# A change to a kernel

A Trainium2 kernel in Tile. Each change is traced through the code before it is run; then its result is given, and at the end why.

## The inputs

The reference program's inputs, by name, type and shape:

~~~text
x: float32 [8, 512, 512]
ctx_2048: float32 [8, 64, 512]
mask_BxS2_ik0: int32 [8, 64]
g_xattn: float32 [1]
g_ffn: float32 [1]
L0_xattn_Wq: float32 [512, 512]
L0_xattn_bq: float32 [512]
L0_xattn_Wk: float32 [512, 512]
L0_xattn_bk: float32 [512]
L0_xattn_Wv: float32 [512, 512]
L0_xattn_bv: float32 [512]
L0_xattn_Wo: float32 [512, 512]
L0_xattn_bo: float32 [512]
L0_xattn_ln_gamma: float32 [512]
L0_xattn_ln_beta: float32 [512]
L0_xattn_residual_scale: float32 []
L0_ffn_gate_w: float32 [2048, 512]
L0_ffn_gate_b: float32 [2048]
L0_ffn_val_w: float32 [2048, 512]
L0_ffn_val_b: float32 [2048]
L0_ffn_out_w: float32 [512, 2048]
L0_ffn_out_b: float32 [512]
~~~

## The kernel

This version passes the check below. Parts that the changes do not touch are left out, as marked.

~~~python
import math
from contextlib import ExitStack
import concourse.bass as bass
import concourse.tile as tile
from concourse import mybir
from concourse.masks import make_identity
from concourse._compat import with_exitstack
F32 = mybir.dt.float32
BF16 = mybir.dt.bfloat16
I32 = mybir.dt.int32
U8 = mybir.dt.uint8
AF = mybir.ActivationFunctionType
ALU = mybir.AluOpType
AX = mybir.AxisListType
P = 128
# ... lines 16 to 22 left out
def common_path(
# ... lines 24 to 43 left out
    val_w: bass.AP,
# ... lines 45 to 48 left out
):
    nc = tc.nc
    NT, D = x.shape
    T, B = mask.shape
    S = NT // B
    F = gate_w.shape[1]
    NH = 16
    HD = D // NH
    DC = D // P
    FC = F // P
    ST = S // P
    CT = B * T // P
    NW = 512
    ROWS = 32
    rsqrt_hd = 1.0 / max(math.sqrt(HD), 1e-8)
    assert D == NW and HD == 32 and T == 64 and DC == 4 and ST == 4 and F == 4 * NW
# ... lines 65 to 77 left out
    const = ctx.enter_context(tc.tile_pool(name="const", bufs=1))
    xpool = ctx.enter_context(tc.tile_pool(name="xpool", bufs=1))
    work = ctx.enter_context(tc.tile_pool(name="work", bufs=1))
    psum = ctx.enter_context(tc.tile_pool(name="psum", bufs=4, space=bass.MemoryType.PSUM))
    psum4 = ctx.enter_context(tc.tile_pool(name="psum4", bufs=4, space=bass.MemoryType.PSUM))
    dram = ctx.enter_context(tc.tile_pool(name="dram", bufs=2, space=bass.MemoryType.DRAM))
    def bank():
        return psum.tile([P, NW], F32, tag="bank", name="bank")
# ... lines 86 to 89 left out
    ones = const.tile([P, P], F32, name="ones")
    nc.gpsimd.memset(ones, 1.0)
    mhalf = const.tile([P, ST], F32, name="mhalf")
    nc.gpsimd.memset(mhalf, -0.5)
    magic = const.tile([P, 1], F32, name="magic")
    nc.gpsimd.memset(magic, MAGIC)
    nmagic = const.tile([P, 1], F32, name="nmagic")
    nc.gpsimd.memset(nmagic, -MAGIC)
    kT = const.tile([P, DC, B * T], F32, name="kT")
    vtok = const.tile([P, CT, D], F32, name="vtok")
    vx = [const.tile([P, DC, 2, HD], F32, name=f"vx{i}") for i in range(2)]
    wo_sb = const.tile([P, DC, D], F32, name="wo_sb")
    cT_in = [work.tile([P, B * T], F32, tag="prob", name="cT_in", bufs=4) for _ in range(DC)]
    wk_sb = [work.tile([P, D], F32, tag="cT", name="wk_sb", bufs=DC) for _ in range(DC)]
    wv_sb = wo_sb
    bv_bc = work.tile([P, 2, S], F32, tag="R", name="bv_bc", bufs=1)[:, 0, :]
    for c in range(DC):
        nc.sync.dma_start(out=cT_in[c], in_=cxT[c * P : (c + 1) * P, :])
        nc.sync.dma_start(out=wk_sb[c], in_=wk[c * P : (c + 1) * P, :])
# ... lines 109 to 119 stand in the diff
    scal = const.tile([P, 3], F32, name="scal")
    for i, v in enumerate((g_xattn, g_ffn, rs_in)):
        bcast(v, scal[:, i : i + 1])
    nc.sync.dma_start(out=wv_sb, in_=wv.rearrange("(c p) o -> p c o", p=P))
    bcast(bv, bv_bc)
    wq_sb = const.tile([P, DC, D], F32, name="wq_sb")
    nc.sync.dma_start(out=wq_sb, in_=wq.rearrange("(c p) o -> p c o", p=P))
    bq_sb = const.tile([P, DC], F32, name="bq_sb")
    nc.sync.dma_start(out=bq_sb, in_=bq)
    gam_bc = const.tile([P, D], F32, name="gam_bc")
    bcast(ln_gamma, gam_bc)
    bet_bc = const.tile([P, D], F32, name="bet_bc")
    bcast(ln_beta, bet_bc)
    bo_bc = const.tile([P, D], F32, name="bo_bc")
    ob_bc = const.tile([P, D], F32, name="ob_bc")
    esc = const.tile([P, B], F32, name="esc")
    esh = const.tile([P, B], F32, name="esh")
    attend_f = const.tile([P, B], F32, name="attend_f")
    most = const.tile([P, B], F32, name="most")
    def constants():
        nc.vector.tensor_copy(attend_f, mask_i)
        nc.vector.tensor_scalar(attend_f, attend_f, 0.5, None, ALU.is_gt)
        nc.vector.tensor_scalar(esc, attend_f, rsqrt_hd, None, ALU.mult)
        nc.vector.tensor_scalar(esh, attend_f, 50.0, -50.0, ALU.mult, ALU.add)
        nc.scalar.activation(tg, scal[:, 0:2], AF.Tanh)
        nc.vector.tensor_scalar(rs[:, 0:1], scal[:, 2:3], 0.0, RES_SCALE_MAX, ALU.max, ALU.min)
        nc.vector.tensor_tensor(rs[:, 1:2], rs[:, 0:1], rs[:, 0:1], ALU.mult)
        nc.vector.tensor_scalar(gam_bc, gam_bc, tg[:, 0:1], None, ALU.mult)
        nc.vector.tensor_scalar(bet_bc, bet_bc, tg[:, 0:1], None, ALU.mult)
    def sum_bounds():
        ps = bank()
        nc.tensor.matmul(ps[:, 0:B], ones, attend_f, start=True, stop=True)
        nc.vector.tensor_scalar(most, ps[:, 0:B], 0.5, 1e21, ALU.is_lt, ALU.mult)
        nc.vector.tensor_scalar(most, most, 1e9, None, ALU.add)
    tg = const.tile([P, 2], F32, name="tg")
    rs = const.tile([P, 2], F32, name="rs")
    mvall = const.tile([P, B * ST, 2], F32, name="mvall")
    ksum = const.tile([P, DC], F32, name="ksum")
    nok = const.tile([P, B], F32, name="nok")
    def rsqrt(dst, var, n=1):
# ... lines 160 to 175 stand in the diff
            hs = work.tile([P, D], F32, tag="hs", name="hs", bufs=2)
            nc.vector.tensor_scalar(
                hs, src, mv[:, t, 0:1], rstd[:, t : t + 1], ALU.subtract, ALU.mult
            )
# ... lines 180 to 185 stand in the diff
            hs = st_[b, "hs", t]
            ps = bank()
            for c in range(DC):
                nc.tensor.transpose(ps[:, c * P : (c + 1) * P], hs[:, c * P : (c + 1) * P], ident)
            nc.scalar.copy(
# ... lines 191 to 196 stand in the diff
            nc.tensor.matmul(
                ps, wq_sb[:, c, o * P : (o + 1) * P], hT[:, c, :],
                start=(c == 0), stop=(c == DC - 1),
            )
        qT = work.tile([P, S], F32, tag="qT", name="qT", bufs=DC)
        nc.scalar.activation(qT, ps, AF.Identity, bias=bq_sb[:, o : o + 1])
        st_[b, "qT", o] = qT
    def pair_up(b):
        src = vtok[(b % 2) * T : (b % 2 + 1) * T, b // 2, :].rearrange(
            "p (a e j r d) -> p e r a j d", e=2, j=2, r=2, d=HD
        )
        for q in range(2):
            dst = vx[b % 2][q * T : (q + 1) * T].rearrange("p (a e) j d -> p e a j d", e=2)
            for e in range(2):
                nc.gpsimd.tensor_copy(dst[:, e], src[:, e, q ^ e])
    def scores(b, a, pool, tag, prpool=work, prtag="prob"):
        banks = [pool.tile([P, NW], F32, tag=tag, name=tag) for _ in range(4)]
        for e in range(2):
            o = 2 * a + e
            for r, ps in enumerate(banks):
                rows = slice(r * HD, (r + 1) * HD)
                q = r % 2 ^ e
                nc.tensor.matmul(
                    ps[q * T : (q + 1) * T, :],
                    kT[rows, o, b * T : (b + 1) * T], st_[b, "qT", o][rows, :],
                    start=True, stop=True,
                )
        prs = []
        for ps in banks:
            pr = prpool.tile([P, S], F32, tag=prtag, name=prtag, bufs=4)
            nc.scalar.activation(
                pr, ps, AF.Exp, scale=esc[:, b : b + 1], bias=esh[:, b : b + 1]
            )
            prs.append(pr)
        st_[b, "pr", a] = prs
    def sums(b, a):
        banks = bank(), bank()
        for q, ps in enumerate(banks):
            for r, pr in enumerate(st_[b, "pr", a]):
                rows = slice(q * T, (q + 1) * T)
                nc.tensor.matmul(
                    ps[r * HD : (r + 1) * HD, :], ones[rows, :HD], pr[rows, :],
                    start=True, stop=True,
                )
        den = work.tile([P, 2, S], F32, tag="den", name="den", bufs=1)
        for q, ps in enumerate(banks):
            nc.scalar.copy(den[:, q, :], ps)
        rows = dram.tile([4, 2 * S], F32, tag="rows", name="rows")
        nc.sync.dma_start(out=rows, in_=den[0:P:HD].rearrange("r q n -> r (q n)"))
        dense = work.tile([P, S // 16], F32, tag="dense", name="dense", bufs=2)
        nc.sync.dma_start(out=dense, in_=rows.rearrange("r (c n) -> (r c) n", n=S // 16))
        st_[b, "dense", a] = dense
    def spread(b, a):
        if a == 0:
            st_[b, "rden"] = work.tile([P, 2, S // 16], F32, tag="rden", name="rden", bufs=2)
        rden = st_[b, "rden"][:, a, :]
        nc.vector.reciprocal(rden, st_[b, "dense", a])
        over = dram.tile([4, 2, S], F32, tag="over", name="over")
        nc.sync.dma_start(
            out=over.rearrange("r q s -> r (q s)").rearrange("r (c n) -> (r c) n", n=S // 16),
            in_=rden,
        )
        R = work.tile([P, 2, S], F32, tag="R", name="R", bufs=1)
        for r in range(4):
            nc.sync.dma_start(
                out=R[r * HD : (r + 1) * HD], in_=over[r].partition_broadcast(HD)
            )
        st_[b, "R", a] = R
    def values(b, a):
        prs, R = st_[b, "pr", a], st_[b, "R", a]
        banks = bank(), bank()
        for e in range(2):
            for r in range(4):
                q = r % 2 ^ e
                rows = slice(q * T, (q + 1) * T)
                nc.tensor.matmul(
                    banks[q][r * HD : (r + 1) * HD, :],
                    vx[b % 2][rows, 2 * a + e, r // 2, :], prs[r][rows, :],
                    start=True, stop=True,
                )
        for q, ps in enumerate(banks):
            cT = work.tile([P, S], F32, tag="cT", name="cT", bufs=DC)
            nc.vector.tensor_tensor(cT, ps, R[:, q, :], ALU.mult)
            st_[b, "cT", 2 * a + q] = cT
# ... lines 281 to 287 left out
    def project_out(b, t):
        mv = mvall[:, b * ST + t, :]
        ps = bank()
        for c in range(DC):
            nc.tensor.matmul(
                ps, st_[b, "cT", c][:, t * P : (t + 1) * P], wo_sb[:, c, :],
                start=(c == 0), stop=(c == DC - 1),
            )
        if t == 0:
            st_[b, "d"] = work.tile([P, ST, D], F32, tag="d", name="d")
        d = st_[b, "d"][:, t, :]
        nc.vector.tensor_tensor(d, ps, bo_bc, ALU.add)
        st = work.tile([P, 6], F32, tag="lnd_st", name="lnd_st", bufs=2)
        nc.vector.bn_stats(st, d)
        nc.vector.bn_aggr(mv, st)
        nc.vector.scalar_tensor_tensor(d, d, mv[:, 0:1], gam_bc, ALU.subtract, ALU.mult)
    def add_delta(b):
        a = work.tile([P, ST], F32, tag="lnd_a", name="lnd_a", bufs=2)
        nc.vector.tensor_scalar(
            a, mvall[:, b * ST : (b + 1) * ST, 1], rs[:, 1:2], None, ALU.mult
        )
        rsqrt(a, a, ST)
        nc.vector.tensor_scalar(a, a, rs[:, 0:1], None, ALU.mult)
        for t in range(ST):
            xs = xt[b * ST + t]
            nc.vector.scalar_tensor_tensor(
                xs, st_[b, "d"][:, t, :], a[:, t : t + 1], xs, ALU.mult, ALU.add
            )
    def verdict():
        chk = work.tile([P, 4], F32, tag="chk", name="chk")
        ok = work.tile([P, B], F32, tag="chk_n", name="chk_n")
        nc.vector.tensor_scalar(ok, nok, DC * 16 - 0.5, None, ALU.is_gt)
        nc.vector.tensor_reduce(chk[:, 0:1], ok, AX.X, ALU.min)
        for i, t in enumerate((mvall.rearrange("p t s -> p (t s)"), ksum)):
            fin = work.tile([P, t.shape[1]], F32, tag=f"fin{i}", name=f"fin{i}")
            nc.vector.tensor_scalar(fin, t, 0.0, 0.0, ALU.mult, ALU.is_equal)
            nc.vector.tensor_reduce(chk[:, i + 1 : i + 2], fin, AX.X, ALU.min)
        nc.vector.tensor_reduce(chk[:, 3:4], chk[:, 0:3], AX.X, ALU.add)
        nc.vector.tensor_scalar(chk[:, 3:4], chk[:, 3:4], 2.5, None, ALU.is_lt)
        ps = bank()
        nc.tensor.matmul(ps[:, 0:1], ones, chk[:, 3:4], start=True, stop=True)
        nc.vector.tensor_copy(bad, ps[:, 0:1])
    FP8 = mybir.dt.float8e4
    weights = {}
    gw = const.tile([P, 3], F32, name="gw")
    unit = const.tile([P, 3], F32, name="unit")
    for name, chunks in (("gate", DC), ("val", DC), ("out", FC)):
        weights[name] = const.tile([P, chunks, F * DC // chunks], FP8, name=f"{name}_tern")
    def ternary_load(name, w, chunks):
        per = chunks // DC
        part = []
        for q in range(DC):
            raw = stage.tile([P, F], F32, tag="wraw", name="wraw", bufs=DC)
            nc.sync.dma_start(
                out=raw.rearrange("p (c n) -> p c n", c=per),
                in_=w[q * per * P : (q + 1) * per * P, :].rearrange("(c p) n -> p c n", p=P),
            )
            part.append(raw)
        acc = stage.tile([P, DC], F32, tag="acc", name="acc", bufs=2)
        half = stage.tile([P, 3], F32, tag="half", name="half", bufs=2)
        st_[name] = part, half, acc
    def magnitude(name, q):
        part, _, acc = st_[name]
        junk = stage.tile([P, F], FP8, tag="junk", name="junk")
        nc.scalar.activation(
            junk, part[q], AF.Abs, accum_out=acc[:, q : q + 1], saturate=False
        )
    def mean(i, name):
        _, half, acc = st_[name]
        tot = stage.tile([P, 1], F32, tag="tot", name="tot", bufs=2)
        nc.vector.tensor_reduce(tot, acc, AX.X, ALU.add)
        ps = bank()
        nc.tensor.matmul(ps[:, 0:1], ones, tot, start=True, stop=True)
        g = gw[:, i : i + 1]
        nc.vector.tensor_scalar(g, ps[:, 0:1], 1.0 / (F * D), 1e-5, ALU.mult, ALU.max)
        nc.vector.tensor_scalar(half[:, 0:1], g, 0.5, None, ALU.mult)
        nc.vector.tensor_scalar(half[:, 1:2], g, -0.5, None, ALU.mult)
        nc.vector.reciprocal(half[:, 2:3], g)
    def ternary(name, q, rounded):
        part, half, _ = st_[name]
        flat = weights[name].rearrange("p c n -> p (c n)").rearrange("p (q m) -> p q m", q=DC)
        if rounded:
            w = part[q]
            nc.scalar.activation(w, w, AF.Identity, scale=half[:, 2:3], bias=magic)
            nc.scalar.activation(flat[:, q, :], w, AF.Sign, bias=nmagic, saturate=False)
            return
        neg = stage.tile([P, F], BF16, tag="wneg", name="wneg")
        nc.vector.tensor_scalar(neg, part[q], half[:, 1:2], None, ALU.is_lt)
        nc.vector.scalar_tensor_tensor(
            flat[:, q, :], part[q], half[:, 0:1], neg, ALU.is_gt, ALU.subtract, saturate=False
        )
    brow = const.tile([4 * ROWS, 2, NW], BF16, name="brow")
    def bias_load():
        bt = stage.tile([P, 2 * NW], F32, tag="bt", name="bt")
        nc.sync.dma_start(out=bt, in_=gv_rows)
        st_["bt"] = bt
    def bias_rows():
        bt = st_["bt"]
        rg = stage.tile([P, 1], F32, tag="rg", name="rg")
        m3 = stage.tile([P, 3], F32, tag="m3", name="m3")
        for r in range(4):
            rows = slice(r * ROWS, (r + 1) * ROWS)
            nc.vector.reciprocal(rg[rows, :], gw[rows, r % 2 : r % 2 + 1])
# ... lines 391 to 398 left out
        for i in range(3):
            bp = stage.tile([P, 2 * NW], BF16, tag="wneg", name="bp")
# ... lines 401 to 410 left out
    nc.gpsimd.memset(u, 0.0)
    def ffn_stats(b, step):
        if step == 0:
            mv = fp.tile([P, ST, 2], F32, tag="ln2_mv", name="ln2_mv", bufs=2)
            rstd = fp.tile([P, ST], F32, tag="ln2_r", name="ln2_r", bufs=2)
            nm = fp.tile([P, ST], F32, tag="ln2_n", name="ln2_n", bufs=2)
            gx = fp.tile([P, ST], F32, tag="x_g", name="x_g", bufs=2)
            st_[b, "ln2"] = mv, rstd, nm, gx
        mv, rstd, nm, gx = st_[b, "ln2"]
        if step < 2:
            for i in range(2 * step, 2 * step + 2):
                st = fp.tile([P, 6], F32, tag="ln2_st", name="ln2_st", bufs=2)
                nc.vector.bn_stats(st, xt[b * ST + i])
                nc.vector.bn_aggr(mv[:, i, :], st)
            if step:
                nc.vector.tensor_scalar(nm, mv[:, :, 0], -1.0, None, ALU.mult)
                rsqrt(rstd, mv[:, :, 1], ST)
            return
# ... lines 429 to 435 stand in the diff
            return
        if step < 5:
            for i in range(2 * step - 6, 2 * step - 4):
                nc.vector.tensor_reduce(
                    gx[:, i : i + 1], st_[b, "h2", i], AX.X, ALU.max, apply_absolute_value=True
                )
            return
        nc.vector.tensor_tensor(gx, gx, rstd, ALU.mult)
        nc.vector.tensor_scalar(gx, gx, 1e-5, 1.0 / QMAX, ALU.max, ALU.mult)
        s = fp.tile([P, ST], F32, tag="x_s", name="x_s", bufs=2)
        nc.vector.reciprocal(s, gx)
        nc.vector.tensor_tensor(rstd, rstd, s, ALU.mult)
        sgv = fp.tile([P, 2, ST], F32, tag="sgv", name="sgv", bufs=2)
        for i in range(2):
            nc.vector.tensor_scalar(sgv[:, i, :], gx, unit[:, i : i + 1], None, ALU.mult)
        ub = fp.tile([P, ST, 3], BF16, tag="ub", name="ub", bufs=2)
        ur = fp.tile([P, ST], F32, tag="ur", name="ur", bufs=2)
        nc.vector.tensor_copy(ub[:, :, 0], s)
        nc.vector.tensor_tensor(ur, s, ub[:, :, 0], ALU.subtract)
        nc.vector.tensor_copy(ub[:, :, 1], ur)
        nc.vector.tensor_tensor(ub[:, :, 2], ur, ub[:, :, 1], ALU.subtract)
        for r in range(4):
            nc.gpsimd.tensor_copy(
                u[:, :, r * ROWS : r * ROWS + 9].rearrange("p g (j i) -> p g j i", i=3),
                ub.unsqueeze(3).to_broadcast([P, ST, 3, 3]),
            )
        uT = fp.tile([P, ST, P], BF16, tag="uT", name="uT", bufs=2)
        nc.sync.dma_start_transpose(out=uT, in_=u.rearrange("p g k -> p (g k)"))
        st_[b, "in"] = rstd, sgv, uT
    def ffn_in(b, i):
        h2, s = st_[b, "h2", i], st_[b, "in"][0]
        nc.scalar.activation(h2, h2, AF.Identity, scale=s[:, i : i + 1], bias=magic)
        xq = fp.tile([P, D], BF16, tag="xq", name="xq", bufs=2)
        nc.vector.tensor_scalar(xq, h2, MAGIC, None, ALU.subtract)
        xqT = fp.tile([P, DC, P], BF16, tag="xqT", name="xqT", bufs=2)
# ... lines 471 to 482 stand in the diff
        for r, ps in enumerate(four):
            cols = slice((2 * jj + r // 2) * NW, (2 * jj + r // 2 + 1) * NW)
            w = weights["val" if r % 2 else "gate"]
            for c in range(DC):
                nc.tensor.matmul(
                    ps, xqT[:, c, :], w[:, c, cols], start=False, stop=(c == DC - 1)
                )
        for k in range(2):
            cols = slice((2 * jj + k) * NW, (2 * jj + k + 1) * NW)
            gate = fp.tile([P, NW], F32, tag="gate", name="gate", bufs=3)
            nc.scalar.activation(gate, four[2 * k], AF.Silu, scale=sgv[:, 0, i : i + 1])
            nc.vector.scalar_tensor_tensor(
                h[:, cols], four[2 * k + 1], sgv[:, 1, i : i + 1], gate, ALU.mult, ALU.mult
            )
    def ffn_quant(b, i):
        h = st_[b, "h", i]
        gx = fp.tile([P, 1], F32, tag="h_g", name="h_g", bufs=4)
        nc.vector.tensor_reduce(gx, h, AX.X, ALU.max, apply_absolute_value=True)
        nc.vector.tensor_scalar(gx, gx, 1e-5, 1.0 / QMAX, ALU.max, ALU.mult)
        s = fp.tile([P, 1], F32, tag="h_s", name="h_s", bufs=4)
        nc.vector.reciprocal(s, gx)
        so = fp.tile([P, 1], F32, tag="so", name="so", bufs=4)
        nc.gpsimd.tensor_tensor(so, gx, unit[:, 2:3], ALU.mult)
        st_[b, "so", i] = so
        st_[b, "h_s", i] = s
    def ffn_quant2(b, i):
        h, s = st_[b, "h", i], st_[b, "h_s", i]
        for half in range(2):
            cols = slice(half * F // 2, (half + 1) * F // 2)
# ... lines 512 to 518 stand in the diff
        t = b * ST + i
        ps = bank()
        for c in range(FC):
            hqT = st_[b, "hqT", i, c // (FC // 2)]
            nc.tensor.matmul(
                ps, hqT[:, c % (FC // 2), :], weights["out"][:, c, :],
                start=(c == 0), stop=(c == FC - 1),
            )
        o = fp.tile([P, D], F32, tag="o", name="o", bufs=2)
        nc.vector.scalar_tensor_tensor(o, ps, st_[b, "so", i], xt[t], ALU.mult, ALU.add)
        nc.sync.dma_start(out=out[t * P : (t + 1) * P, :], in_=o)
# ... lines 530 to 540 stand in the diff
            nc.tensor.matmul(
                kbanks[o], wk_sb[c][:, o * P : (o + 1) * P], cT_in[c],
                start=(c == 0), stop=(c == DC - 1),
            )
    for o in range(DC):
        nc.scalar.activation(
            kT[:, o, :], kbanks[o], AF.Identity, bias=bk_sb[:, o : o + 1],
            accum_out=ksum[:, o : o + 1],
        )
    constants()
    for t in range(0, ST, 2):
        ln1(0, t, t + 1)
        ln1_turn(0, t, t + 1)
    for t in range(CT):
        ps = bank()
        for c in range(DC):
            nc.tensor.matmul(
                ps, cT_in[c][:, t * P : (t + 1) * P], wv_sb[:, c, :],
                start=(c == 0), stop=(c == DC - 1),
            )
        nc.vector.tensor_tensor(vtok[:, t, :], ps, bv_bc, ALU.add)
        magnitude("gate", t)
    for r in range(4):
        src = wo.rearrange("(c g p) n -> g p c n", g=4, p=HD)[r]
        dst = wo_sb[r * HD : (r + 1) * HD]
        if r % 2 == 0:
            nc.sync.dma_start(out=dst, in_=src)
            continue
# ... lines 569 to 583 stand in the diff
        if done[name] < len(tiles):
            part(*tiles[done[name]])
# ... lines 586 to 685 stand in the diff
        project_out(b, 0)
# ... lines 687 to 804 stand in the diff
    ctx: ExitStack,
    tc: tile.TileContext,
    x: bass.AP,
    cx: bass.AP,
    mask: bass.AP,
    g_xattn: bass.AP,
    g_ffn: bass.AP,
    rs_in: bass.AP,
    wq: bass.AP,
    wk: bass.AP,
    wv: bass.AP,
    wo: bass.AP,
    bq: bass.AP,
    bk: bass.AP,
    bv: bass.AP,
    bo: bass.AP,
    ln_gamma: bass.AP,
    ln_beta: bass.AP,
    gate_w: bass.AP,
    gate_b: bass.AP,
    val_w: bass.AP,
# ... lines 826 to 829 left out
):
    nc = tc.nc
    NT, D = x.shape
    T, B = mask.shape
    S = NT // B
    F = gate_b.shape[0]
    NH = 16
    HD = D // NH
    DC = D // P
    FC = F // P
    ST = S // P
    NTILE = NT // P
    CT = B * T // P
    NW = 512
    rsqrt_hd = 1.0 / max(math.sqrt(HD), 1e-8)
    bound = 50.0 / rsqrt_hd
    assert D == NW and HD == 32 and T == 64 and DC == 4 and ST == 4
    const = ctx.enter_context(tc.tile_pool(name="const", bufs=1))
    wtern = ctx.enter_context(tc.tile_pool(name="wtern", bufs=1))
    x_lo = ctx.enter_context(tc.tile_pool(name="x_lo", bufs=1))
    psum = ctx.enter_context(tc.tile_pool(name="psum", bufs=8, space=bass.MemoryType.PSUM))
    def bank(dtype=F32):
        return psum.tile([P, NW if dtype == F32 else 2 * NW], dtype, tag="bank", name="bank")
# ... lines 853 to 863 left out
    xt = [
        x_lo.tile([P, D], F32, tag=f"x{i}", name=f"x{i}") for i in range(N_LO * ST)
    ]
    def load_x(b):
        for t in range(b * ST, (b + 1) * ST):
            nc.sync.dma_start(out=xt[t], in_=x[t * P : (t + 1) * P, :])
    def rsqrt(dst, var, n=1):
        nc.vector.tensor_scalar(dst, var, EPS, None, ALU.add)
        nc.gpsimd.tensor_tensor(dst, dst, mhalf[:, :n], ALU.pow)
# ... lines 873 to 882 left out
    work = attn.enter_context(tc.tile_pool(name="work", bufs=1))
# ... lines 884 to 897 left out
    load_x(0)
# ... lines 899 to 926 left out
    tg = const.tile([P, 2], F32, name="tg")
    nc.scalar.activation(tg, scal[:, 0:2], AF.Tanh)
# ... lines 929 to 931 left out
    nc.vector.tensor_scalar(gam_bc, gam_bc, tg[:, 0:1], None, ALU.mult)
    nc.vector.tensor_scalar(bet_bc, bet_bc, tg[:, 0:1], None, ALU.mult)
    def layernorm_stats(src, tag):
        st = work.tile([P, 6], F32, tag=f"{tag}_st", name=f"{tag}_st", bufs=2)
        nc.vector.bn_stats(st, src)
        mv = work.tile([P, 2], F32, tag=f"{tag}_mv", name=f"{tag}_mv", bufs=6)
        nc.vector.bn_aggr(mv, st)
        return mv
    def ln1(b):
        hT = work.tile([P, DC, S], F32, tag="T8", name="hT")
        for t in range(ST):
            src = xt[b * ST + t]
            mv = layernorm_stats(src, "ln1")
            rstd = work.tile([P, 1], F32, tag="ln1_r", name="ln1_r", bufs=4)
            rsqrt(rstd, mv[:, 1:2])
            hs = work.tile([P, D], F32, tag="hs", name="hs", bufs=2)
            nc.vector.tensor_scalar(hs, src, mv[:, 0:1], rstd, ALU.subtract, ALU.mult)
            nc.gpsimd.tensor_tensor(src, src, bet_bc, ALU.add)
            ps = bank()
            for c in range(DC):
                nc.tensor.transpose(ps[:, c * P : (c + 1) * P], hs[:, c * P : (c + 1) * P], ident)
            nc.scalar.copy(
                hT[:, :, t * P : (t + 1) * P], ps.rearrange("p (c t) -> p c t", c=DC)
            )
        return hT
    def queries(hT):
        qT = work.tile([P, DC, S], F32, tag="qT", name="qT")
        for o in range(DC):
            ps = bank()
            for c in range(DC):
                nc.tensor.matmul(
                    ps, wq_sb[:, c, o * P : (o + 1) * P], hT[:, c, :],
                    start=(c == 0), stop=(c == DC - 1),
                )
            raw = work.tile([P, S], F32, tag="raw", name="q_raw", bufs=2)
            nc.scalar.activation(raw, ps, AF.Identity, bias=bq_sb[:, o : o + 1])
            nan_to_num(qT[:, o, :], raw, work)
        return qT
    def pair_up(b):
        for h in range(P // HD):
            rows = slice(h * HD, (h + 1) * HD)
            nc.gpsimd.tensor_copy(
                kp[rows, :, (h % 2) * T : (h % 2 + 1) * T], kT[rows, :, b * T : (b + 1) * T]
            )
        src = vtok[(b % 2) * T : (b % 2 + 1) * T, b // 2, :].rearrange(
            "p (n h d) -> p n h d", h=2, d=HD
        )
        for hh in range(2):
            nc.scalar.copy(vp[hh * T : (hh + 1) * T, :, hh, 0:HD], src[:, :, hh, :])
    def attend(b, qT):
        ctok = work.tile([P, ST, D], F32, tag="ctok", name="ctok")
        for o in range(DC):
            pr = work.tile([P, 2, S], F32, tag="prob", name="prob", bufs=2)
            for j in range(2):
                rows = slice(j * 2 * HD, (j + 1) * 2 * HD)
                ps = bank()
# ... lines 988 to 991 left out
            for half in range(2):
                ps = bank()
                pc = ps[:, : 4 * 2 * (HD + 1)].rearrange("p (t n d) -> p t n d", t=2, d=HD + 1)
                for i in range(2):
                    t = half * 2 + i
# ... lines 997 to 1005 left out
                nc.vector.tensor_tensor(
                    ctok[:, half * 2 : half * 2 + 2, o * P : (o + 1) * P].rearrange(
# ... lines 1008 to 1014 left out
    def ctx_T(ctok):
        cT = work.tile([P, DC, S], F32, tag="T8", name="cT")
        for t in range(ST):
            ps = bank()
# ... lines 1019 to 1026 left out
    def project_out(b, cT):
        for t in range(ST):
            ps = bank()
# ... lines 1030 to 1038 left out
            mv = layernorm_stats(d, "lnd")
            a = work.tile([P, 1], F32, tag="lnd_a", name="lnd_a", bufs=4)
            nc.vector.tensor_scalar(a, mv[:, 1:2], rs[:, 1:2], None, ALU.mult)
            rsqrt(a, a)
            nc.vector.tensor_scalar(a, a, rs[:, 0:1], None, ALU.mult)
            nc.vector.scalar_tensor_tensor(d, d, mv[:, 0:1], gam_bc, ALU.subtract, ALU.mult)
            xs = xt[b * ST + t]
            nc.vector.scalar_tensor_tensor(xs, d, a, xs, ALU.mult, ALU.add)
    weights = {}
    gw = const.tile([P, 3], F32, name="gw")
    def ternary(i, name, w, chunks):
# ... lines 1050 to 1054 left out
        acc = stage.tile([P, DC], F32, tag="acc", name="acc", bufs=2)
        for q in range(DC):
            raw = stage.tile([P, F], F32, tag="wraw", name="wraw", bufs=DC)
# ... lines 1058 to 1063 left out
        tot = stage.tile([P, 1], F32, tag="tot", name="tot", bufs=2)
        nc.vector.tensor_reduce(tot, acc, AX.X, ALU.add)
        ps = bank()
        nc.tensor.matmul(ps[:, 0:1], ones, tot, start=True, stop=True)
        g = gw[:, i : i + 1]
        nc.vector.tensor_scalar(g, ps[:, 0:1], 1.0 / (F * D), 1e-5, ALU.mult, ALU.max)
        half = stage.tile([P, 2], F32, tag="half", name="half", bufs=2)
        nc.vector.tensor_scalar(half[:, 0:1], g, 0.5, None, ALU.mult)
        nc.vector.tensor_scalar(half[:, 1:2], g, -0.5, None, ALU.mult)
        for q in range(DC):
            neg = stage.tile([P, F], BF16, tag="wneg", name="wneg", bufs=1)
            nc.vector.tensor_scalar(neg, part[q], half[:, 1:2], None, ALU.is_lt)
            nc.vector.scalar_tensor_tensor(
                flat[:, q, :], part[q], half[:, 0:1], neg, ALU.is_gt, ALU.subtract
# ... lines 1078 to 1082 left out
    for c in range(CT):
        ps = bank()
# ... lines 1085 to 1087 left out
    for o in range(DC):
        ps = bank()
# ... lines 1090 to 1097 left out
    for t in range(CT):
        ps = bank()
# ... lines 1100 to 1109 left out
    stage = staging.enter_context(tc.tile_pool(name="stage", bufs=1, side="right"))
    for b in range(B):
        if b == N_LO - 1:
            staging.close()
            x_hi = ctx.enter_context(tc.tile_pool(name="x_hi", bufs=1, side="right"))
            for i in range(N_LO * ST, NTILE):
                xt.append(x_hi.tile([P, D], F32, tag=f"x{i}", name=f"x{i}"))
        if b + 1 < B:
            load_x(b + 1)
        if b == 0:
            hT = ln1(0)
        pair_up(b)
        qT = queries(hT)
        if b == 0:
            ternary(0, "gate", gate_w, DC)
        ctok = attend(b, qT)
        if b == 0:
            ternary(1, "val", val_w, DC)
        cT = ctx_T(ctok)
        project_out(b, cT)
        if b == 1:
            ternary(2, "out", out_w, FC)
        if b + 1 < B:
            hT = ln1(b + 1)
    attn.close()
    fp = ctx.enter_context(tc.tile_pool(name="fp", bufs=1))
# ... lines 1136 to 1139 left out
    ob_bc = fp.tile([P, D], F32, name="ob_bc")
    bcast(out_b, ob_bc)
    nc.vector.tensor_scalar(ob_bc, ob_bc, tg[:, 1:2], None, ALU.mult)
    unit = fp.tile([P, 3], F32, name="unit")
    nc.vector.tensor_scalar(unit, gw, 1.0 / QMAX, None, ALU.mult)
    nc.vector.tensor_scalar(unit[:, 2:3], unit[:, 2:3], tg[:, 1:2], None, ALU.mult)
    wg, wv_t, wo_t = weights["gate"], weights["val"], weights["out"]
# ... lines 1147 to 1154 left out
    def ffn_in(t):
        xs = xt[t]
        st = fp.tile([P, 6], F32, tag="ln2_st", name="ln2_st", bufs=2)
        nc.vector.bn_stats(st, xs)
        mv = fp.tile([P, 2], F32, tag="ln2_mv", name="ln2_mv", bufs=2)
        nc.vector.bn_aggr(mv, st)
        rstd = fp.tile([P, 1], F32, tag="ln2_r", name="ln2_r", bufs=2)
        rsqrt(rstd, mv[:, 1:2])
        h2 = fp.tile([P, D], F32, tag="h2", name="h2", bufs=2)
        nc.vector.tensor_scalar(h2, xs, mv[:, 0:1], rstd, ALU.subtract, ALU.mult)
        nc.gpsimd.tensor_tensor(xs, xs, ob_bc, ALU.add)
        gx, s = scale_of(h2, "x")
        sgv = fp.tile([P, 2], F32, tag="sgv", name="sgv", bufs=4)
        nc.vector.tensor_scalar(sgv, unit[:, 0:2], gx, None, ALU.mult)
        nc.vector.tensor_scalar(h2, h2, s, MAGIC, ALU.mult, ALU.add)
        xq = fp.tile([P, D], BF16, tag="xq", name="xq", bufs=2)
        nc.vector.tensor_scalar(xq, h2, MAGIC, None, ALU.subtract)
        ps = bank(BF16)
# ... lines 1173 to 1177 left out
    def ffn_mid(xqT, sgv):
        h = fp.tile([P, F], F32, tag="h", name="h", bufs=3)
        for j in range(F // NW):
            cols = slice(j * NW, (j + 1) * NW)
            pg, pv = bank(), bank()
# ... lines 1183 to 1191 left out
            val = fp.tile([P, NW], F32, tag="val", name="val", bufs=4)
            nc.vector.scalar_tensor_tensor(
                val, pv, sgv[:, 1:2], vb_bc[:, cols], ALU.mult, ALU.add
            )
            nc.gpsimd.tensor_tensor(h[:, cols], h[:, cols], val, ALU.mult)
        gx, s = scale_of(h, "h")
        so = fp.tile([P, 1], F32, tag="so", name="so", bufs=4)
        nc.vector.tensor_scalar(so, gx, unit[:, 2:3], None, ALU.mult)
# ... lines 1200 to 1203 left out
    def ffn_out(t, hq, so):
        hqT = fp.tile([P, FC, P], BF16, tag="hqT", name="hqT", bufs=2)
        per = 2 * NW // P
        for q in range(FC // per):
            ps = bank(BF16)
# ... lines 1209 to 1213 left out
            nc.scalar.copy(
                hqT[:, q * per : (q + 1) * per, :].rearrange("p c t -> p (c t)"), ps
            )
        ps = bank()
        for c in range(FC):
            nc.tensor.matmul(ps, hqT[:, c, :], wo_t[:, c, :], start=(c == 0), stop=(c == FC - 1))
        o = fp.tile([P, D], F32, tag="o", name="o", bufs=3)
        nc.vector.scalar_tensor_tensor(o, ps, so, xt[t], ALU.mult, ALU.add)
# ... lines 1222 to 1224 left out
    for t in range(NTILE):
        mid = ffn_mid(*ready)
        if t + 1 < NTILE:
            ready = ffn_in(t + 1)
        if last is not None:
            ffn_out(*last)
        last = (t, *mid)
    ffn_out(*last)
# ... lines 1233 to 1236 left out
):
    nc = tc.nc
    with tc.tile_pool(name="flag", bufs=1) as flag:
# ... lines 1240 to 1249 left out
):
# ... lines 1251 to 1254 left out
    B, S, D = x.shape
# ... lines 1256 to 1267 left out
    args = {
# ... lines 1269 to 1288 left out
        "val_w": turned(L0_ffn_val_w),
# ... lines 1290 to 1305 left out
~~~

## The check

Each version is built for the chip and then run in the instruction-level simulator with its race detector on. The run must end, and the outputs must be finite and agree with the reference within bounds. A version can fail by a data race, a semaphore race, a deadlock, NaN or inf, wrong values, a read of memory that it has not written, or a refusal by the build. The simulator fills memory that was never written with NaN and refuses most reads of bytes that still belong to an earlier tile. Tile gives a tile its slot at its first write; tiles of one tag take their slots in the order in which the code first writes them, while other ready work may be reordered; a deadlock over slots is found when the kernel is built.

## Change 1, to the kernel above

~~~diff
--- before.py
+++ after.py
@@ -109,11 +109,12 @@
     bk_sb = const.tile([P, DC], F32, name="bk_sb")
     nc.sync.dma_start(out=bk_sb, in_=bk)
     xt = {}
-    def load_x(b):
-        for t in range(b * ST, (b + 1) * ST):
-            xt[t] = xpool.tile([P, D], F32, tag="x", name="x", bufs=16)
-            nc.sync.dma_start(out=xt[t], in_=x[t * P : (t + 1) * P, :])
-    load_x(0)
+    def load_x(*ts):
+        for t in ts:
+            if t < B * ST:
+                xt[t] = xpool.tile([P, D], F32, tag="x", name="x", bufs=16)
+                nc.sync.dma_start(out=xt[t], in_=x[t * P : (t + 1) * P, :])
+    load_x(*range(ST))
     mask_i = const.tile([P, B], I32, name="mask_i")
     for hh in range(2):
         nc.sync.dma_start(out=mask_i[hh * T : (hh + 1) * T, :], in_=mask)
@@ -160,16 +161,23 @@
         nc.vector.tensor_scalar(dst, var, EPS, None, ALU.add)
         nc.gpsimd.tensor_tensor(dst, dst, mhalf[:, :n], ALU.pow)
     st_ = {}
-    def ln1_stats(b):
-        mv = work.tile([P, ST, 2], F32, tag="ln1_mv", name="ln1_mv", bufs=2)
-        for t in range(ST):
+    def ln1_stats(b, *ts):
+        if b >= B:
+            return
+        if 0 in ts:
+            mv = work.tile([P, ST, 2], F32, tag="ln1_mv", name="ln1_mv", bufs=2)
+            rstd = work.tile([P, ST], F32, tag="ln1_r", name="ln1_r", bufs=2)
+            st_[b, "ln1"] = mv, rstd
+        mv, rstd = st_[b, "ln1"]
+        for t in ts:
             st = work.tile([P, 6], F32, tag="ln1_st", name="ln1_st", bufs=2)
             nc.vector.bn_stats(st, xt[b * ST + t])
             nc.vector.bn_aggr(mv[:, t, :], st)
-        rstd = work.tile([P, ST], F32, tag="ln1_r", name="ln1_r", bufs=2)
-        rsqrt(rstd, mv[:, :, 1], ST)
-        st_[b, "ln1"] = mv, rstd
+        if ST - 1 in ts:
+            rsqrt(rstd, mv[:, :, 1], ST)
     def ln1(b, *ts):
+        if b >= B:
+            return
         mv, rstd = st_[b, "ln1"]
         for t in ts:
             src = xt[b * ST + t]
@@ -180,6 +188,8 @@
             nc.gpsimd.tensor_tensor(src, src, bet_bc, ALU.add)
             st_[b, "hs", t] = hs
     def ln1_turn(b, *ts):
+        if b >= B:
+            return
         if 0 in ts:
             st_[b, "hT"] = work.tile([P, DC, S], F32, tag="hT", name="hT")
         for t in ts:
@@ -191,6 +201,8 @@
                 st_[b, "hT"][:, :, t * P : (t + 1) * P], ps.rearrange("p (c t) -> p c t", c=DC)
             )
     def queries(b, o):
+        if b >= B:
+            return
         hT = st_[b, "hT"]
         ps = bank()
         for c in range(DC):
@@ -429,7 +441,7 @@
         if step == 2:
             for i in range(ST):
                 xs = xt[b * ST + i]
-                h2 = fp.tile([P, D], F32, tag="h2", name="h2", bufs=ST)
+                h2 = fp.tile([P, D], F32, tag="h2", name="h2", bufs=ST + 1)
                 nc.scalar.activation(h2, xs, AF.Identity, bias=nm[:, i : i + 1])
                 nc.gpsimd.tensor_tensor(xs, xs, ob_bc, ALU.add)
                 st_[b, "h2", i] = h2
@@ -471,12 +483,12 @@
         nc.sync.dma_start_transpose(out=xqT, in_=xq)
         st_[b, "xqT", i] = xqT
         st_[b, "h", i] = None
-    def ffn_mid(b, i, jj):
+    def ffn_mid(b, i, jj, pool=psum4, tag="four"):
         xqT, sgv, uT = st_[b, "xqT", i], *st_[b, "in"][1:]
         if jj == 0:
             st_[b, "h", i] = fp.tile([P, F], F32, tag="h", name="h", bufs=2)
         h = st_[b, "h", i]
-        four = [psum4.tile([P, NW], F32, tag="four", name="four") for _ in range(4)]
+        four = [pool.tile([P, NW], F32, tag=tag, name=tag) for _ in range(4)]
         for r, ps in enumerate(four):
             rows = slice(r * ROWS, (r + 1) * ROWS)
             nc.tensor.matmul(ps, uT[rows, i, :], brow[rows, jj, :], start=True, stop=False)
@@ -512,7 +524,8 @@
             hq = fp.tile([P, F // 2], BF16, tag="hq", name="hq", bufs=2)
             nc.scalar.activation(h[:, cols], h[:, cols], AF.Identity, scale=s, bias=magic)
             nc.vector.tensor_scalar(hq, h[:, cols], MAGIC, None, ALU.subtract)
-            hqT = fp.tile([P, FC // 2, P], BF16, tag="hqT", name="hqT", bufs=2)
+            pool, tag, bufs = (work, "prob", 4) if i and b == B - 1 else (fp, "hqT", 2)
+            hqT = pool.tile([P, FC // 2, P], BF16, tag=tag, name="hqT", bufs=bufs)
             nc.sync.dma_start_transpose(out=hqT, in_=hq)
             st_[b, "hqT", i, half] = hqT
     def ffn_out(b, i):
@@ -530,11 +543,11 @@
     staging, fp = ExitStack(), None
     stage = staging.enter_context(tc.tile_pool(name="stage", bufs=1, side="right"))
     ternary_load("gate", gate_w, DC)
-    load_x(1)
+    load_x(*range(ST, 2 * ST))
     bias_load()
     bcast(bo, bo_bc)
     bcast(out_b, ob_bc)
-    ln1_stats(0)
+    ln1_stats(0, *range(ST))
     kbanks = [bank() for _ in range(DC)]
     for c in range(DC):
         for o in range(DC):
@@ -569,15 +582,10 @@
         for q in range(2):
             nc.sync.dma_start(out=dst[:, q::2, :], in_=src[:, 1 - q :: 2, :])
     pair_up(0)
+    ln1_stats(1, *range(ST))
     queries(0, 0)
     queries(0, 1)
     mean(0, "gate")
-    ternary("gate", 0, False)
-    queries(0, 2)
-    ternary("gate", 1, True)
-    ternary("gate", 2, False)
-    queries(0, 3)
-    ternary_load("val", val_w, DC)
     tiles = [(f, i) for f in range(B) for i in range(ST)]
     done = {"in": 0, "mid": 0, "max": 0, "quant": 0, "out": 0}
     def take(name, part):
@@ -586,100 +594,90 @@
             done[name] += 1
     def tile_in():
         take("in", ffn_in)
-    def tile_mid(half):
-        ffn_mid(*tiles[done["mid"]], half)
+    def tile_mid(half, *home):
+        ffn_mid(*tiles[done["mid"]], half, *home)
         done["mid"] += half
     def tile_max():
         take("max", ffn_quant)
     def tile_quant():
         take("quant", ffn_quant2)
     def tile_out():
-        if done["out"] < done["quant"]:
-            take("out", ffn_out)
-    def ln1_of(b, *ts):
-        if b < B:
-            ln1(b, *ts)
-    def turn_of(b, *ts):
-        if b < B:
-            ln1_turn(b, *ts)
-    def query(b, o):
-        if b < B:
-            queries(b, o)
+        take("out", ffn_out)
     def attend_first():
-        ln1_stats(1)
+        scores(0, 0, psum4, "four")
+        ternary("gate", 0, False)
+        queries(0, 2)
+        ternary("gate", 1, True)
+        sums(0, 0)
         ln1(1, 0, 1)
-        scores(0, 0, psum4, "four")
+        queries(0, 3)
+        ternary("gate", 2, False)
         ternary("gate", 3, True)
+        ternary_load("val", val_w, DC)
+        scores(0, 1, psum4, "four", stage, "prob2")
         ln1_turn(1, 0, 1)
         ln1(1, 2, 3)
-        sums(0, 0)
+        spread(0, 0)
         ln1_turn(1, 2, 3)
-        scores(0, 1, psum4, "four", stage, "prob2")
-        query(1, 0)
+        sums(0, 1)
+        queries(1, 0)
         magnitude("val", 0)
         magnitude("val", 1)
-        spread(0, 0)
-        sums(0, 1)
-        query(1, 1)
+        queries(1, 1)
         magnitude("val", 2)
-        query(1, 2)
         magnitude("val", 3)
         spread(0, 1)
         values(0, 0)
-        query(1, 3)
         mean(1, "val")
+        values(0, 1)
         ternary("val", 0, False)
         ternary("val", 1, True)
-        values(0, 1)
+        pair_up(1)
+        project_out(0, 0)
         ternary("val", 2, False)
         ternary("val", 3, True)
         ternary_load("out", out_w, FC)
-        load_x(2)
-        pair_up(1)
-        for t in range(ST):
+        load_x(*range(2 * ST, 3 * ST))
+        for t in range(1, ST):
             project_out(0, t)
-            magnitude("out", t)
         sum_bounds()
         check_sums(0)
-        ln1_stats(2)
-        ln1(2, 0, 1)
-        add_delta(0)
-    def last_weights(step):
-        if step == 0:
-            mean(2, "out")
-            bias_rows()
-        if step == 1:
-            ternary("out", 0, False)
-            ternary("out", 1, True)
-        if step == 2:
-            ternary("out", 2, False)
-            ternary("out", 3, True)
-            nc.vector.tensor_scalar(ob_bc, ob_bc, tg[:, 1:2], None, ALU.mult)
-            nc.vector.tensor_copy(unit, gw)
-            nc.vector.tensor_scalar(unit[:, 2:3], unit[:, 2:3], tg[:, 1:2], None, ALU.mult)
     def attend_second(b):
         nonlocal fp
         scores(b, 0, psum4, "four")
+        add_delta(b - 1)
+        ln1_stats(b + 1, *range(ST))
+        queries(b, 2)
+        sums(b, 0)
+        queries(b, 3)
+        ln1(b + 1, 0, 1)
+        magnitude("out", 0)
+        magnitude("out", 1)
+        scores(b, 1, psum4, "four", stage, "prob2")
         ln1_turn(b + 1, 0, 1)
         ln1(b + 1, 2, 3)
-        sums(b, 0)
-        ln1_turn(b + 1, 2, 3)
-        query(b + 1, 0)
-        last_weights(0)
-        scores(b, 1, psum4, "four", stage, "prob2")
-        query(b + 1, 1)
         spread(b, 0)
         sums(b, 1)
-        last_weights(1)
-        query(b + 1, 2)
+        ln1_turn(b + 1, 2, 3)
+        magnitude("out", 2)
+        magnitude("out", 3)
+        queries(b + 1, 0)
+        bias_rows()
+        queries(b + 1, 1)
+        spread(b, 1)
         values(b, 0)
-        spread(b, 1)
-        query(b + 1, 3)
-        last_weights(2)
+        mean(2, "out")
         values(b, 1)
+        ternary("out", 0, False)
+        ternary("out", 1, True)
+        ternary("out", 2, False)
+        ternary("out", 3, True)
+        nc.vector.tensor_scalar(ob_bc, ob_bc, tg[:, 1:2], None, ALU.mult)
+        nc.vector.tensor_copy(unit, gw)
+        nc.vector.tensor_scalar(unit[:, 2:3], unit[:, 2:3], tg[:, 1:2], None, ALU.mult)
         staging.close()
         fp = ctx.enter_context(tc.tile_pool(name="fp", bufs=1, side="right"))
-        load_x(b + 2)
+        load_x(*range(3 * ST, 4 * ST))
         for step in range(6):
             ffn_stats(b - 1, step)
         pair_up(b + 1)
@@ -687,118 +685,104 @@
         tile_in()
         project_out(b, 1)
         tile_in()
+        project_out(b, 2)
         tile_mid(0)
-        project_out(b, 2)
+        project_out(b, 3)
         tile_mid(1)
-        tile_max()
-        project_out(b, 3)
-        tile_mid(0)
-        tile_quant()
         check_sums(b)
-        ln1_stats(b + 2)
-        ln1_of(b + 2, 0, 1)
+        ln1_stats(b + 2, 0, 1, 2)
     def attend(b):
         scores(b, 0, psum, "bank")
+        tile_max()
+        ln1_stats(b + 1, 3)
         add_delta(b - 1)
-        if b == 2:
-            turn_of(b + 1, 0, 1)
-            tile_mid(1)
-            tile_out()
-            tile_max()
-            ln1_of(b + 1, 2, 3)
-            sums(b, 0)
-            tile_in()
-            tile_mid(0)
-            tile_quant()
-        else:
-            tile_mid(0)
-            turn_of(b + 1, 0, 1)
-            sums(b, 0)
-            ln1_of(b + 1, 2, 3)
-        tile_in()
-        tile_out()
-        ffn_stats(b - 1, 0)
-        tile_mid(1)
-        ffn_stats(b - 1, 1)
-        turn_of(b + 1, 2, 3)
-        tile_max()
-        query(b + 1, 0)
-        spread(b, 0)
-        ffn_stats(b - 1, 2)
+        queries(b, 2)
         tile_quant()
         tile_mid(0)
-        ffn_stats(b - 1, 3)
-        query(b + 1, 1)
-        ffn_stats(b - 1, 4)
-        ffn_stats(b - 1, 5)
-        values(b, 0)
+        tile_in()
+        sums(b, 0)
+        ln1(b + 1, 0, 1)
+        ffn_stats(b - 1, 0)
+        queries(b, 3)
+        ffn_stats(b - 1, 1)
         tile_mid(1)
-        tile_in()
-        scores(b, 1, psum, "bank")
+        spread(b, 0)
+        ln1_turn(b + 1, 0, 1)
+        ln1(b + 1, 2, 3)
         tile_max()
         tile_out()
+        load_x((b + 2) * ST)
         tile_quant()
+        values(b, 0)
         tile_mid(0)
-        sums(b, 1)
-        query(b + 1, 2)
+        ffn_stats(b - 1, 2)
+        ln1_turn(b + 1, 2, 3)
+        scores(b, 1, psum, "bank")
+        ffn_stats(b - 1, 3)
+        queries(b + 1, 0)
         tile_in()
         tile_mid(1)
+        ffn_stats(b - 1, 4)
+        sums(b, 1)
         tile_max()
         tile_out()
-        if b + 2 < B:
-            load_x(b + 2)
+        load_x((b + 2) * ST + 1)
+        tile_quant()
+        ffn_stats(b - 1, 5)
+        tile_mid(0)
         spread(b, 1)
+        queries(b + 1, 1)
+        tile_in()
+        tile_mid(1)
+        ln1_stats(b + 2, 0)
+        tile_max()
+        tile_out()
+        load_x((b + 2) * ST + 2)
         tile_quant()
         values(b, 1)
         tile_mid(0)
-        query(b + 1, 3)
-        tile_in()
-        tile_mid(1)
+        ln1_stats(b + 2, 1)
         if b + 1 < B:
             pair_up(b + 1)
         project_out(b, 0)
-        tile_max()
+        tile_in()
+        project_out(b, 1)
         tile_out()
-        tile_quant()
-        project_out(b, 1)
-        if b + 2 < B:
-            ln1_stats(b + 2)
+        load_x((b + 2) * ST + 3)
         project_out(b, 2)
         check_sums(b)
         project_out(b, 3)
-        ln1_of(b + 2, 0, 1)
+        tile_mid(1)
+        ln1_stats(b + 2, 2)
     attend_first()
     attend_second(1)
     for b in range(2, B):
         attend(b)
+    add_delta(B - 1)
+    tile_max()
     tile_mid(0)
-    add_delta(B - 1)
-    tile_in()
-    tile_out()
+    tile_quant()
     ffn_stats(B - 1, 0)
     ffn_stats(B - 1, 1)
-    tile_mid(1)
+    tile_mid(1, psum, "bank")
+    tile_in()
     ffn_stats(B - 1, 2)
     tile_max()
-    verdict()
-    tile_mid(0)
+    tile_out()
+    tile_quant()
     ffn_stats(B - 1, 3)
-    tile_quant()
     ffn_stats(B - 1, 4)
     ffn_stats(B - 1, 5)
-    tile_in()
-    tile_out()
-    tile_mid(1)
-    tile_max()
+    verdict()
     while done["mid"] < len(tiles):
         tile_mid(0)
+        tile_in()
+        tile_mid(1, psum, "bank")
+        tile_max()
+        tile_out()
         tile_quant()
-        tile_in()
+    while done["out"] < len(tiles):
         tile_out()
-        tile_mid(1)
-        tile_max()
-    tile_quant()
-    tile_out()
     in_order(first)
 @with_exitstack
 def general_path(
~~~

### Trace

1. Hunks in the diff's order.
   - `load_x(*ts)`: tag `x`, 16 slots, guarded by `t < B * ST`.
   - `ln1_stats(b, *ts)`: `ln1_mv`, `ln1_r`, built in parts.
   - `b >= B` returns in `ln1`, `ln1_turn`, `queries`.
   - `h2`: `bufs=ST + 1`.
   - `ffn_mid`: PSUM pool and tag become arguments.
   - `hqT`: tag `prob` of `work` for the last batch when `i` is nonzero.
   - Prologue: `ln1_stats(1)` comes early; the gate ternaries, the last two queries and the `val` load move to `attend_first`.
   - `tile_out` loses its guard; three wrappers and `last_weights` go.
   - `attend_first`, `attend_second`, `attend` and the tail are reordered.

2. The value of B. `magnitude("gate", t)` runs over `range(CT)` and must fill DC = 4 columns of `acc`, so CT = 4 and B = 8. There are 32 FFN tiles.

3. Are `mv` and `rstd` complete before `ln1` reads them? For b = 3, `attend_second(1)` runs `ln1_stats(3, 0, 1, 2)` after loading x tiles 12..15. `attend(2)` runs `ln1_stats(3, 3)`, which meets `if ST - 1 in ts` and calls `rsqrt`, all before `ln1(3, 0, 1)`. For b = 4, statistics 0, 1 and 2 follow the loads of tiles 16, 17 and 18; statistic 3 runs in `attend(3)` after tile 19 loads. With 2 slots, mv(4) takes mv(2)'s, whose last reader `ln1(2, 2, 3)` is past. At b = 6 and 7 the early returns, the load guard and the test `b + 1 < B` before `pair_up(b + 1)` cover every index beyond B.

4. Is the unguarded `tile_out` ever ahead of `tile_quant`? `attend_second` ends with in=2, mid=1, max=quant=out=0.
   `attend(2)` gives max 1, quant 1, mid(0) of tile 1, in 3, mid 2, max 2, out 1, quant 2, mid(0) of tile 2, in 4, mid 3, max 3, out 2, quant 3, mid(0) of tile 3, in 5, mid 4, max 4, out 3, quant 4, mid(0) of tile 4, in 6, out 4, mid 5.
   It ends at in=6, mid=5, others 4, exactly four more each. Every out follows its quant, and each later quant follows the previous out, so two `hqT` slots suffice. `attend(7)` ends at in=26, mid=25, others 24.

5. FFN slots in that order. `xqT` has 2: tile 2's in follows mid(1) of tile 0, and tile 4's follows mid(1) of tile 2. `h` has 2: tile 2's first write follows quant of tile 0. For `h2`, `ffn_stats(1, 2)` runs when in=3, leaving tile 3 unread; one old tile plus four new ones is five, the new count. Tile 4's `tile_in` runs after `ffn_stats(1, 5)` sets `st_[1, "in"]`.

6. Can an x load wait on its own successors? xt[16] takes xt[0]'s slot. xt[0]'s last reader is `ffn_out(0, 0)`, and `load_x((b + 2) * ST)` comes after that first `tile_out`. Tiles 17, 18, 19 follow outs of tiles 1, 2, 3. `attend(3)` starts at out=4, and xt[20] replaces xt[4]; the pattern holds.

7. Attention slots. `hT` has one: `queries(0, 3)` precedes `ln1_turn(1, 0, 1)`, and `queries(b, 3)` precedes `ln1_turn(b + 1, 0, 1)` in both later functions. `qT` has four: `queries(1, 0)` replaces qT(0,0) after `scores(0, 0)`; `queries(1, 2)` replaces qT(0,2) after `scores(0, 1)`. Each score has its two queries first. `hs` alternates pair and turn. In `attend`, `prob` is reused by `scores(b, 1, ...)` only after `values(b, 0)`; `prob2` is reused after `values(0, 1)`.

8. Does `R`, with one slot, deadlock in `attend_second`? `spread(b, 1)` stands before `values(b, 0)`, which still reads R(b,0). The new R's first write waits for that read. `values(b, 0)` needs only old probabilities, the old R, the `vx` that `pair_up(b)` wrote, two banks and `cT` slots freed by `project_out(b - 1, ...)`, none depending on the new R. Ready work on other engines, that of `values(b, 0)` included, may pass the waiting DMA, so no cycle forms. In `attend` the value step comes first.

9. PSUM: does any holder of tag `bank` need a later bank? `scores` takes four and frees them through `Exp`. `sums` frees by copy; `values` by a multiply waiting only for DMAs already issued. In the tail `ffn_mid(..., psum, "bank")` frees four through Silu and the product. Rows r*32 go to four different banks, so no two row tiles write one bank together; the Trainium skill calls that pairing the collision. Pools total 4 + 4 banks.

10. Weights. All four gate ternaries precede `ternary_load("val")`, so the four `wraw` slots free; likewise val before out. `bias_rows` now precedes `mean(2, "out")`, but its printed read is `gw[rows, r % 2 ...]`, columns 0 and 1, set by earlier means. Lines 391 to 398 are left out. `unit` is copied after `mean(2)`. All `stage` users precede `staging.close()`.

11. Residual order: `add_delta(b - 1)` precedes `ffn_stats(b - 1, 0)` and the next `d` in `project_out(b, 0)`. `pair_up(b + 1)` overwrites the `vx` last read by `values(b - 1, 1)`.

12. Space, since `h2` adds 2048 bytes. Large tiles: const about 71,680 (u taken as 1,024, ident as 512), xpool 32,768, work 53,248, fp 51,200 (h2 10,240, h 16,384, gate 6,144, hq, hqT and o 4,096 each, xq, xqT and uT 2,048 each), together 208,896. Small tiles at 32-byte padding: const 832, work 1,440, fp 960, giving 212,128. The Trainium skill leaves 224 − 16 KiB = 212,992, so about 864 bytes stay, less whatever the hidden lines allocate (`check_sums` for one). Printed large `stage` tiles also sum to 51,200: wraw 32,768, prob2 8,192, bt and wneg 4,096 each, junk 2,048. That much fits already, leaving only several hundred bytes of small tiles to find. Tight, but nothing printed exceeds it.

13. Tail: max 25, mid(0) of 25, quant 25 with two `h` live, in 27, `h2` again 1 + 4, out 25, quant 26. The loop runs mid 26..31, each after its in; the last loop drains out to 32. `hqT` in `prob` is [8,128] bf16 = 2048 bytes, the size of a 512-column fp32 tile, and the slots free after `values(7, 1)`.

14. The forecast is a pass. The riskiest new access is the x reload into a slot still read by the FFN, closed by the `tile_out()` before each `load_x`. Residual risk is the few hundred bytes of space and the R wait in step 8.

Verdict before the run: it passes the check (chance of passing: 80 in 100).

### Result

The version passed the check.

## Why change 1 passed

A near version deadlocked:

~~~text
DeadlockException: Deadlock detected!
Tile h2_5513 (needed by I-5514, InstActivation from kernel.py::445) is waiting for a slot of tag 'h2' (without tag= or offset=, a tile's tag is its name) of pool 'fp' (bufs=5); all of that tag's slots are held by h2_5004, h2_5007, h2_5504, h2_5507, h2_5510.
If the tiles on a line above must be live at the same time, raise bufs= for their tag or give some of them another tag.
  line 1286, in kernel: with tile.TileContext(nc) as tc:
~~~

From that version to this one:

~~~diff
--- before.py
+++ after.py
@@ -766,6 +766,6 @@
     ffn_stats(B - 1, 1)
     tile_mid(1, psum, "bank")
+    tile_in()
     ffn_stats(B - 1, 2)
-    tile_in()
     tile_max()
     tile_out()
~~~

The deciding place is tag `h2` of pool `fp`, with `bufs=ST + 1`, five slots. `ffn_stats(b, 2)` writes four new `h2` tiles, so only one older tile may still be unread then. An `h2` tile is last read in `ffn_in`, by the subtraction of `MAGIC` into `xq`.

`attend(7)` leaves in=26: tiles 26 and 27 are not yet taken in. The `tile_in()` after `tile_mid(1, psum, "bank")` takes tile 26, so one old tile plus four new ones make five.

The near version has that `tile_in()` after `ffn_stats(B - 1, 2)`. Two old plus four new make six. Its message fits: `h2_5004` and `h2_5007` are likely tiles 26 and 27, `h2_5504`, `h2_5507` and `h2_5510` the first three new ones, and `h2_5513`, needed by the activation I-5514, finds no slot. Tile 26's release stands in the call that follows. The later `tile_in()` starts with a ScalarE activation too, so it is likely held behind I-5514; the message does not print that order.

The slot count comes from the code; the deadlock from the message. It was found at build.

In `attend`, the `tile_in()` before `ffn_stats(b - 1, 0)` leaves one old tile as well.

On a chip. No chip run of this version is shown, and a pass in the simulator leaves that open.

The trace in hindsight. The forecast was right. Steps 5 and 13 decided it: five slots against one old and four new `h2` tiles, with step 13's "in 27, `h2` again 1 + 4" naming the tail order whose reversal deadlocked. The large-tile total of 208,896 bytes, the 212,128 total and the margin of 864 recount if const's 832 takes in one 32-byte tile that is not printed, such as `bad` (the printed small const tiles give 800), as do the `attend(2)` counts and the tail. Step 14 ranked the x reload as the riskiest access; the near run shows that the `h2` slots were at least as tight. The pass settles the two open doubts: the space, which in step 12 rested partly on left-out lines and an assumed size of `u` and `ident`, and the wait on `R` in step 8, which rested on reasoning about reordering.

To carry over. When a change reorders a software pipeline whose one stage first-writes several tiles of a tag at once, count at that call, in the tail as well as the steady loop, the older tiles whose last read is still to come, and compare the sum with `bufs`.
